# A change to a kernel

A Trainium2 kernel in Tile for eight cores. Each change is traced through the code before it is run; then its result is given, and at the end why.

## The inputs

From the reference program:

~~~python
kernel_name = 'mk_recurrent_d1_jaxref_r4_507147'
~~~

The reference program's inputs, by name, type and shape, before any split over the cores:

~~~text
L0_attn_x: bfloat16 [8, 1024, 256]
L0_attn_input_weights: bfloat16 [256, 256]
L0_attn_xis: bfloat16 [256]
L0_attn_proj_matrix: bfloat16 [256, 256]
L0_ffn_w1_w: bfloat16 [1024, 256]
L0_ffn_w1_s: bfloat16 [1024]
L0_ffn_w2_w: bfloat16 [1024, 256]
L0_ffn_w2_s: bfloat16 [1024]
L0_ffn_h1_w: bfloat16 [1024, 1024]
L0_ffn_h1_s: bfloat16 [1024]
L0_ffn_h2_w: bfloat16 [1024, 1024]
L0_ffn_h2_s: bfloat16 [1024]
L0_ffn_w3_w: bfloat16 [256, 1024]
L0_ffn_w3_s: bfloat16 [256]
~~~

## The kernel

This version passes the check below.

~~~python
import math
import concourse.bass as bass
from concourse import mybir
from concourse.libnrt import logical_to_physical_core_id
from concourse.masks import make_identity
from concourse.replica_groups import get_dma_mask_from_physical
BF = mybir.dt.bfloat16
F32 = mybir.dt.float32
ACT = mybir.ActivationFunctionType
ALU = mybir.AluOpType
ET = mybir.EngineType
CORES = ("core_a", "core_b", "hbm")
CHUNKS = [[0, 1], [2, 3], [4], [5], [6], [7]]
XI = [[0, 1, 2, 3], [4, 6, 5, 7]]
A11, A12, NA22, S1, S2, S3, S4 = range(7)
def input_shard_spec():
    return {
        "L0_attn_x": (CORES, None, None),
        "L0_ffn_h1_w": (("core_a", "core_b"), "hbm"),
        "L0_ffn_h2_w": (("core_a", "core_b"), "hbm"),
        "L0_ffn_h2_s": (("core_a", "core_b"),),
        "L0_ffn_w3_w": (None, CORES),
        "L0_attn_input_weights": (CORES, None),
    }
def kernel(tc, ins, outs):
    nc = tc.nc
    x, out = ins["L0_attn_x"], outs[0]
    w1, w2 = ins["L0_ffn_w1_w"], ins["L0_ffn_w2_w"]
    h1w, h2w, w3 = ins["L0_ffn_h1_w"], ins["L0_ffn_h2_w"], ins["L0_ffn_w3_w"]
    xis = ins["L0_attn_xis"]
    V, G, S, PE = nc.vector, nc.gpsimd, nc.scalar, nc.tensor
    with (
        tc.sbuf_pool(name="const", bufs=1) as cp,
        tc.sbuf_pool(name="work", bufs=2) as wp,
        tc.psum_pool(name="ps", bufs=8) as pp,
    ):
        def ps_f32():
            return pp.tile([128, 512], F32, name="ps", tag="ps")
        def ps_bf():
            return pp.tile([128, 1024], BF, name="psb", tag="ps")
        def flat(ap):
            return ap.rearrange("p a b -> p (a b)")
        ident = cp.tile([128, 128], BF, name="ident")
        x_sb = cp.tile([128, 8, 256], BF, name="x_sb")
        w12_sb = cp.tile([128, 8, 512], BF, name="w12_sb", tag="hB0")
        w12v = w12_sb[:].rearrange("p (a b) n -> p a (b n)", a=4)
        w1_sb, w2_sb = (w12v[:, q, :].rearrange("p (t d) -> p t d", t=4) for q in (0, 1))
        w1T, w2T = (w12v[:, q, :].rearrange("p (k c) -> p k c", k=2) for q in (2, 3))
        wl_sb = cp.tile([128, 2, 128], BF, name="wl_sb")
        pj_sb = cp.tile([128, 512], BF, name="pj_sb")
        iw_sb = cp.tile([32, 256], BF, name="iw_sb")
        h1_sb = cp.tile([128, 1024], BF, name="h1_sb", tag="h1_sb")
        h2_sb = cp.tile([128, 1024], BF, name="h2_sb")
        w3_sb = cp.tile([128, 2, 128], BF, name="w3_sb")
        sca_sb = cp.tile([16, 128], BF, name="sca_sb")
        scb_sb = cp.tile([12, 128], BF, name="scb_sb")
        xis_bc = cp.tile([128, 256], BF, name="xis_bc")
        xv = x[0].rearrange("(p i) d -> p i d", i=8)
        w1v = w1.rearrange("(t p) d -> p t d", p=128)
        w2v = w2.rearrange("(t p) d -> p t d", p=128)
        nc.sync.dma_start(out=x_sb[:, 0:2, :], in_=xv[:, 0:2, :])
        S.dma_start(out=x_sb[:, 2:4, :], in_=xv[:, 2:4, :])
        nc.sync.dma_start(out=w1_sb[:, 0:4, :], in_=w1v[:, 0:4, :])
        S.dma_start(out=w2_sb[:, 0:4, :], in_=w2v[:, 0:4, :])
        S.dma_start(out=x_sb[:, 4:8, :], in_=xv[:, 4:8, :])
        pid = nc.sync.partition_id()
        for q, w in enumerate((w1, w2)):
            nc.sync.dma_start(out=wl_sb[:, q, :], in_=w[bass.ds((pid // 2) * 128 + 512, 128), bass.ds((pid % 2) * 128, 128)])
        nc.sync.dma_start(out=sca_sb[0:8, :], in_=ins["L0_ffn_w1_s"].rearrange("(t p) -> t p", p=128))
        nc.sync.dma_start(out=sca_sb[8:16, :], in_=ins["L0_ffn_w2_s"].rearrange("(t p) -> t p", p=128))
        def load_blocks(dst, src, bs=range(4)):
            sv = src.rearrange("(g c) (k b r) -> b c k g r", c=32, b=4, r=32)
            for b in bs:
                nc.sync.dma_start(
                    out=dst[32 * b : 32 * b + 32, :].rearrange("c (k g r) -> c k g r", r=32, k=sv.shape[2]),
                    in_=sv[b],
                )
        load_blocks(h1_sb, h1w)
        load_blocks(pj_sb, ins["L0_attn_proj_matrix"])
        nc.sync.dma_start(out=iw_sb[:], in_=ins["L0_attn_input_weights"][:, :])
        zero = cp.tile([128, 512], BF, name="zero", tag="zero")
        V.memset(zero[:], 0.0)
        make_identity(nc, ident[:])
        dummy = cp.tile([128, 1], F32, name="dummy")
        eps = cp.tile([128, 1], F32, name="eps")
        V.memset(eps[:], 1e-5)
        nmr = cp.tile([128, 4], F32, name="nmr")
        mhalf = cp.tile([128, 4], F32, name="mhalf")
        V.memset(mhalf[:], -0.5)
        S.activation(dummy[:], zero[:, 0:1], ACT.Sqrt)
        mineW = cp.tile([128, 256], BF, name="mineW")
        evW = cp.tile([128, 8, 256], BF, name="evW", tag="evW")
        pjT = cp.tile([128, 2, 256], BF, name="pjT")
        iwT = cp.tile([128, 2, 32], BF, name="iwT")
        mine = [cp.tile([128, 1792 + 320 * l], BF, name=f"mine{l}") for l in range(2)]
        ev = [cp.tile([128, 8, 1792 + 320 * l], BF, name=f"ev{l}") for l in range(2)]
        recv = [cp.tile([128, 7, 256 * len(c)], BF, name=f"recv{n}") for n, c in enumerate(CHUNKS)]
        sca = cp.tile([128, 16], F32, name="sca")
        scb = cp.tile([128, 12], F32, name="scb")
        bias2 = cp.tile([128, 2], F32, name="bias2")
        xn = cp.tile([128, 8, 512], BF, name="xn", tag="hB1")
        y_sb = [cp.tile([128, 256 * len(c)], BF, name=f"y{n}") for n, c in enumerate(CHUNKS)]
        xnT_all = cp.tile([128, 4, 512], BF, name="xnT", tag="xw")
        xnT = [xnT_all[:, 2 * g : 2 * g + 2, :] for g in range(2)]
        nbc = [cp.tile([128, 512], F32, name=f"nbc{g}", tag=f"nbc{g}") for g in range(2)]
        nhc = cp.tile([128, 2], F32, name="nhc")
        feat = [cp.tile([128, 2, 512], BF, name=f"feat{g}") for g in range(2)]
        s_sb = [cp.tile([128, 4, 256], BF, name=f"s{g}") for g in range(2)]
        hA = [cp.tile([128, 8, 512], BF, name=f"hA{g}", tag=f"hA{g}") for g in range(2)]
        def tr(ps_ap, in_ap):
            n = in_ap.shape[0]
            PE.transpose(ps_ap, in_ap, ident[:n, :n])
        mvs, rss = [], []
        sts = {}
        def ln_bn(t):
            sts[t] = wp.tile([128, 6], F32, name=f"st{t}", bufs=1)
            V.bn_stats(sts[t][:], x_sb[:, t, :])
        def ln_rstd(g, i0=0, i1=4, eng=S):
            if i0 == 0:
                mvs.append(cp.tile([128, 4, 2], F32, name=f"mv{g}"))
                rss.append(cp.tile([128, 4], F32, name=f"rs{g}"))
            for i in range(i0, i1):
                V.bn_aggr(mvs[g][:, i, :], sts[4 * g + i][:])
            if eng is S:
                S.activation(rss[g][:, i0:i1], mvs[g][:, i0:i1, 1], ACT.Sqrt, bias=eps[:])
            else:
                eng.tensor_scalar(rss[g][:, i0:i1], mvs[g][:, i0:i1, 1], 1e-5, None, ALU.add)
                eng.tensor_tensor(rss[g][:, i0:i1], rss[g][:, i0:i1], mhalf[:, i0:i1], ALU.pow)
        def ln_recip(g, i0=0, i1=4):
            V.reciprocal(rss[g][:, i0:i1], rss[g][:, i0:i1])
        def ln_norm(g, i, eng):
            mv, rs = mvs[g], rss[g]
            o, xi = xn[:, 4 * g + i, 0:256], x_sb[:, 4 * g + i, :]
            if eng is S:
                S.activation(o, xi, ACT.Identity, scale=rs[:, i : i + 1], bias=nmr[:, i : i + 1])
            else:
                eng.tensor_scalar(o, xi, mv[:, i, 0:1], rs[:, i : i + 1], ALU.subtract, ALU.mult)
        def xn_transpose(g, eng, i0=0, i1=4):
            n = i1 - i0
            ps = ps_bf()
            for i in range(n):
                for kt in range(2):
                    tr(ps[:, (kt * n + i) * 128 : (kt * n + i + 1) * 128],
                       xn[:, XI[g][i0 + i], kt * 128 : (kt + 1) * 128])
            o = xnT[g][:, :, i0 * 128 : i1 * 128]
            iv = ps[:, 0 : 256 * n].rearrange("p (a b) -> p a b", a=2)
            if eng is S:
                S.copy(o, iv)
            else:
                V.tensor_copy(o, iv)
        def w_transpose(src, dst):
            for h in range(2):
                ps = ps_bf()
                iv = ps[:, 0:512].rearrange("p (a b) -> p a b", a=2)
                for kt in range(2):
                    for i in range(2):
                        tr(iv[:, kt, i * 128 : (i + 1) * 128], src[:, 2 * h + i, kt * 128 : (kt + 1) * 128])
                S.copy(dst[:, :, 256 * h : 256 * h + 256], iv)
        def w_gather():
            ps = ps_bf()
            for q in range(2):
                tr(ps[:, q * 128 : (q + 1) * 128], wl_sb[:, q, :])
            V.tensor_copy(mineW[:], ps[:, 0:256])
            cc.remote_dma_broadcast_einops(evW[:], mineW[:], remote_sem=cc.sems[-1], repeat="R p f -> S p R f")
        raws = {}
        def h_transpose(l, src):
            ps = ps_bf()
            for k in range(4):
                for h in range(2):
                    o = (2 * k + h) * 128
                    tr(ps[:, o : o + 128], src[:, h, k * 128 : (k + 1) * 128])
            raws[l] = cp.tile([128, 1024], BF, name=f"raw{l}", tag="raw")
            V.tensor_copy(raws[l][:], ps[:])
        def h_pieces(l, eng):
            m = mine[l][:, 0:1792].rearrange("p (a b) -> p a b", a=7)
            def blkv(b):
                return m[:, b, :].rearrange("p (k c) -> p k c", k=2)
            rv = raws[l][:].rearrange("p (j c h r) -> p h c j r", j=2, c=2, h=2)
            a11, a12, a21, a22 = rv[:, 0, 0], rv[:, 0, 1], rv[:, 1, 0], rv[:, 1, 1]
            if l:
                eng.tensor_copy(blkv(A11), a11)
                eng.tensor_copy(blkv(A12), a12)
                eng.tensor_scalar(blkv(NA22), a22, -1.0, None, ALU.mult)
            else:
                S.copy(blkv(A11), a11)
                S.copy(blkv(A12), a12)
                S.mul(blkv(NA22), a22, -1.0)
            eng.tensor_tensor(blkv(S1), a21, a22, ALU.add)
            eng.tensor_tensor(blkv(S3), a11, a21, ALU.subtract)
            eng.tensor_tensor(blkv(S2), blkv(S1), a11, ALU.subtract)
            eng.tensor_tensor(blkv(S4), a12, blkv(S2), ALU.subtract)
        def stage1_mm(g, i):
            pab = ps_f32(), ps_f32()
            for q in range(2):
                for kt in range(2):
                    if i < 4:
                        w = (w1T, w2T)[q][:, kt, i * 128 : (i + 1) * 128]
                    else:
                        w = evW[:, 2 * i - 8 + kt, q * 128 : (q + 1) * 128]
                    PE.matmul(pab[q][:], w, xnT[g][:, kt, :], start=kt == 0, stop=kt == 1)
            return pab
        def stage1_half(i, pab, h):
            pab = pab or (ps_f32(), ps_f32())
            o = slice(256 * h, 256 * h + 256)
            for q in range(2):
                for kt in range(2):
                    PE.matmul(pab[q][:, o], (w1T, w2T)[q][:, kt, i * 128 : (i + 1) * 128], xnT[0][:, kt, o],
                              start=h == 0 and kt == 0, stop=kt == 1, skip_group_check=True)
            return pab
        def stage1_post(g, i, pab):
            pa, pb = pab
            sil = wp.tile([128, 512], F32, name="sil", bufs=2)
            S.activation(sil[:], pa[:], ACT.Silu, scale=sca[:, i : i + 1])
            V.scalar_tensor_tensor(hA[g][:, i, :], pb[:], sca[:, 8 + i : 9 + i], sil[:], ALU.mult, ALU.mult)
        def stage1_tile(g, i):
            stage1_post(g, i, stage1_mm(g, i))
        Ts = {}
        def t_tiles(key):
            Ts[key] = [wp.tile([128, 4, 256], BF, name=f"T{n}") for n in range(4)]
        def t_ops(key, src, k0):
            t1, t2, t3, t4 = (t[:, k0 : k0 + 2, :] for t in Ts[key])
            sv = src[:].rearrange("p (k h) n -> p h k n", h=2)[:, :, k0 : k0 + 2, :]
            b11, b12, b21, b22 = sv[:, 0, :, 0:256], sv[:, 0, :, 256:512], sv[:, 1, :, 0:256], sv[:, 1, :, 256:512]
            G.tensor_tensor(t1, b12, b11, ALU.subtract)
            G.tensor_tensor(t2, b22, t1, ALU.subtract)
            G.tensor_tensor(t3, b22, b12, ALU.subtract)
            G.tensor_tensor(t4, t2, b21, ALU.subtract)
        def unit(l, g, src, dst, key, ts, c0, w, fin=False, early=None, keep=None):
            n = len(ts)
            T1, T2, T3, T4 = (t[:, :, c0 : c0 + w] for t in Ts[key])
            sv = src[:].rearrange("p (k h) n -> p h k n", h=2)
            B11, B21 = sv[:, 0, :, c0 : c0 + w], sv[:, 1, :, c0 : c0 + w]
            B22 = sv[:, 1, :, 256 + c0 : 256 + c0 + w]
            P, Q, R, W = ps_f32(), ps_f32(), ps_f32(), ps_f32()
            e = ev[l][:, :, 0:1792].rearrange("p r (b k c) -> p r b k c", b=7, k=2)
            def mm(bank, blk, rhs, first, tis=None):
                for ti, t in enumerate(ts if tis is None else tis):
                    for kt in range(4):
                        PE.matmul(bank[:, ti * w : (ti + 1) * w], e[:, 2 * t + kt // 2, blk, kt % 2, :],
                                  rhs[:, kt, :], start=first and ti == 0 and kt == 0, stop=True,
                                  skip_group_check=True)
            def act(half, c, ap, tis=None):
                if l:
                    a, b = (0, n) if tis is None else (tis[0], tis[-1] + 1)
                    o = dst[:].rearrange("p (k h) n -> p h k n", h=2)[:, half, ts[a] : ts[b - 1] + 1, c + c0 : c + c0 + w]
                    S.activation(o, ap[:, a * w : b * w].rearrange("p (k n) -> p k n", k=b - a), ACT.Gelu)
                    return
                for ti, t in enumerate(ts):
                    if tis is None or ti in tis:
                        j = 2 * t + half
                        S.activation(dst[:, j, c + c0 : c + c0 + w], ap[:, ti * w : (ti + 1) * w], ACT.Gelu,
                                     scale=scb[:, j : j + 1])
            m1 = wp.tile([128, 512], F32, name="m1", bufs=1)
            u2 = wp.tile([128, 512], F32, name="u2")
            u3 = keep or wp.tile([128, 512], F32, name="u3", bufs=1)
            c22 = wp.tile([128, 512], F32, name="c22", bufs=1)
            mm(P, A11, B11, True)
            if fin:
                S.copy(m1[:], P[:])
            else:
                V.tensor_copy(m1[:], P[:])
            mm(Q, S2, T2, True)
            V.tensor_tensor(u2[:], Q[:], m1[:], ALU.add)
            if early:
                early()
            if fin:
                yield
            mm(P, A12, B21, False)
            act(0, 0, P)
            yield
            mm(Q, S3, T3, False)
            V.tensor_tensor(u3[:], Q[:], m1[:], ALU.add)
            yield
            parts = [(0, 2), (2, 3), (3, 4)] if fin else [(0, n)]
            def q22():
                mm(R, S1, T1, True)
                V.tensor_tensor(c22[:], R[:], u3[:], ALU.add)
                act(1, 256, c22)
                if fin:
                    V.tensor_tensor(u2[:], R[:], u2[:], ALU.add)
            def q21():
                mm(W, NA22, T4, True)
                c = wp.tile([128, 512], F32, name="m1", bufs=1) if fin else u3
                V.tensor_tensor(c[:], W[:], u3[:], ALU.add)
                act(1, 0, c)
            (q21 if fin else q22)()
            yield
            if fin:
                q22()
            elif not keep:
                q21()
            yield
            for a, b in parts:
                r = ps_f32() if fin else R
                mm(r, S4, B22, fin, ts[a:b])
                for h in range(1 if fin else 2):
                    k = b - a if fin else (b - a) // 2
                    o = a + h * k
                    V.tensor_tensor(u2[:, o * w : (o + k) * w], r[:, h * k * w : (h + 1) * k * w],
                                    u2[:, o * w : (o + k) * w], ALU.add)
                    act(0, 256, u2, range(o, o + k))
                if fin:
                    yield
        def quarter_left():
            sl = cp.tile([128, 4, 2, 2, 128], BF, name="sl", tag="evW")
            a11, a12, a21, a22 = quarter_blocks()
            V.tensor_tensor(sl[:, 0], a21, a22, ALU.add)
            V.tensor_tensor(sl[:, 1], sl[:, 0], a11, ALU.subtract)
            V.tensor_tensor(sl[:, 2], a11, a21, ALU.subtract)
            V.tensor_tensor(sl[:, 3], a12, sl[:, 1], ALU.subtract)
            return sl
        def quarter_blocks():
            e = ev[0][:, :, NA22 * 256 : NA22 * 256 + 256].rearrange(
                "p (i t j) (k c) -> p i j t k c", i=2, t=2, k=2)
            return e[:, 0, 0], e[:, 0, 1], e[:, 1, 0], e[:, 1, 1]
        def quarter_right(key, eng):
            tl = cp.tile([128, 4, 2, 128], BF, name="tl", tag="h1_sb")
            b11, b12, b21, b22 = quarter_tokens(key)
            eng.tensor_tensor(tl[:, 0], b12, b11, ALU.subtract)
            eng.tensor_tensor(tl[:, 1], b22, tl[:, 0], ALU.subtract)
            eng.tensor_tensor(tl[:, 2], b22, b12, ALU.subtract)
            eng.tensor_tensor(tl[:, 3], tl[:, 1], b21, ALU.subtract)
            return tl
        def quarter_tokens(key):
            t4 = Ts[key][3]
            return [t4[:, 2 * k : 2 * k + 2, 128 * j : 128 * j + 128] for k in range(2) for j in range(2)]
        def quarters(dst, key, sl, tl, us, fill):
            a11, a12, a21, a22 = quarter_blocks()
            b11, b12, b21, b22 = quarter_tokens(key)
            ta = cp.tile([128, 512], F32, name="qa", tag="nbc1")
            tb = wp.tile([128, 512], F32, name="c22", bufs=1)
            m1, u2, u3 = ta[:, 0:256], ta[:, 256:512], tb[:, 0:256]
            def mm(bank, lhs, rhs, first):
                for t in range(2):
                    for k in range(2):
                        PE.matmul(bank[:, t * 128 : (t + 1) * 128], lhs[:, t, k, :], rhs[:, k, :],
                                  start=first and t == 0 and k == 0, stop=True, skip_group_check=True)
            def v(ap):
                return ap.rearrange("p (t n) -> p t n", t=2)
            def uq(i, j):
                return v(us[i][:])[:, :, 128 * j : 128 * j + 128]
            def act(i, j):
                for t in range(2):
                    o = 4 * i + 2 * t + 1
                    S.activation(dst[:, o, 128 * j : 128 * j + 128], uq(i, j)[:, t, :], ACT.Gelu, scale=scb[:, o : o + 1])
            X, Y, Z, W = ps_f32(), ps_f32(), ps_f32(), ps_f32()
            mm(X, a11, b11, True)
            S.copy(m1, X[:, 0:256])
            mm(Y, sl[:, 1], tl[:, 1], True)
            V.tensor_tensor(u2, Y[:, 0:256], m1, ALU.add)
            mm(Z, sl[:, 0], tl[:, 0], True)
            mm(W, a22, tl[:, 3], True)
            fill()
            mm(X, a12, b21, False)
            V.tensor_tensor(uq(0, 0), v(X[:, 0:256]), uq(0, 0), ALU.add)
            act(0, 0)
            mm(Y, sl[:, 2], tl[:, 2], False)
            V.tensor_tensor(u3, Y[:, 0:256], m1, ALU.add)
            V.tensor_tensor(uq(1, 1), v(u3), uq(1, 1), ALU.add)
            V.tensor_tensor(uq(1, 1), v(Z[:, 0:256]), uq(1, 1), ALU.add)
            act(1, 1)
            def rest():
                mm(Z, sl[:, 3], b22, False)
                V.tensor_tensor(uq(1, 0), v(u3), uq(1, 0), ALU.add)
                V.tensor_tensor(uq(1, 0), uq(1, 0), v(W[:, 0:256]), ALU.subtract)
                act(1, 0)
                V.tensor_tensor(uq(0, 1), v(u2), uq(0, 1), ALU.add)
                V.tensor_tensor(uq(0, 1), v(Z[:, 0:256]), uq(0, 1), ALU.add)
                act(0, 1)
            return rest
        def run_keep(*a, early, keep):
            u = unit(*a, early=early, keep=keep)
            for _ in range(4):
                next(u)
            return lambda: next(u, None)
        def run(*a, mid=(), early=None):
            for n, _ in enumerate(unit(*a, early=early)):
                if n < len(mid):
                    mid[n]()
        def norms(g):
            nn = cp.tile([128, 4], F32, name=f"nn{g}")
            nd = tc.dram_tile([4, 128], F32, name=f"nd{g}")
            o, i0, i1 = nn[:], mvs[g][:, :, 1], rss[g][:]
            if g:
                o = o.rearrange("p (a b) -> p a b", a=2)
                i0, i1 = (i.rearrange("p (b a) -> p a b", a=2) for i in (i0, i1))
            G.tensor_tensor(o, i0, i1, ALU.mult)
            G.tensor_tensor(o, o, i1, ALU.mult)
            nc.sync.dma_start(out=nd[:].rearrange("i p -> p i"), in_=nn[:])
            return nd
        def feats(g):
            for r in range(2):
                ps = ps_f32()
                for kt in range(2):
                    PE.matmul(ps[:], pjT[:, kt, r * 128 : (r + 1) * 128], xnT[g][:, kt, :],
                              start=kt == 0, stop=kt == 1)
                V.scalar_tensor_tensor(ps[:], nbc[g][:], nhc[:, r : r + 1], ps[:], ALU.mult, ALU.add)
                S.activation(feat[g][:, r, :], ps[:], ACT.Exp, scale=scb[:, 8 + r : 9 + r])
        def attn(g):
            for t2 in range(2):
                ps = ps_f32()
                for t in range(2):
                    for r in range(2):
                        PE.matmul(ps[:, t * 256 : (t + 1) * 256],
                                  feat[g][:, r, (2 * t2 + t) * 128 : (2 * t2 + t + 1) * 128],
                                  ev[1][:, :, 2048 + 32 * r : 2080 + 32 * r], start=r == 0, stop=r == 1)
                V.tensor_copy(flat(s_sb[g][:, 2 * t2 : 2 * t2 + 2, :]), ps[:])
        EVEN, ODD = (0, 2, 4, 6), (1, 3, 5, 7)
        def last_mm(t, hsrc, ks, ps=None, d0=0, d1=256):
            first = ps is None
            if first:
                ps = ps_f32()
            for n, kt in enumerate(ks):
                PE.matmul(ps[:, d0:d1], hsrc[:, kt, t * 128 : (t + 1) * 128],
                          ev[1][:, kt, 1792 + d0 : 1792 + d1],
                          start=first and n == 0, stop=not first and n == len(ks) - 1, skip_group_check=True)
            return ps
        def last_th(ps, d0=0, d1=256):
            th = wp.tile([128, d1 - d0], F32, name=f"th{d1 - d0}")
            S.activation(th[:], ps[:, d0:d1], ACT.Tanh, scale=0.5)
            return th
        def last_qq(g, t, ps, th, d0=0, d1=256):
            qq = wp.tile([128, d1 - d0], F32, name=f"qq{d1 - d0}")
            V.tensor_tensor(qq[:], ps[:, d0:d1], s_sb[g][:, t, d0:d1], ALU.mult)
            return th, qq, d0, d1
        def last_a(g, t, ps, d0=0, d1=256):
            return last_qq(g, t, ps, last_th(ps, d0, d1), d0, d1)
        def last_b(g, t, tq):
            th, qq, d0, d1 = tq
            sg = wp.tile([128, d1 - d0], BF, name=f"sg{d1 - d0}")
            V.scalar_tensor_tensor(sg[:], th[:], 1.0, qq[:], ALU.add, ALU.mult)
            return sg, d0, d1
        def last_c(g, t, sgd):
            sg, d0, d1 = sgd
            tt = XI[g][t]
            n = next(n for n, c in enumerate(CHUNKS) if tt in c)
            o = CHUNKS[n].index(tt) * 256
            V.tensor_tensor(y_sb[n][:, o + d0 : o + d1], sg[:], x_sb[:, tt, d0:d1], ALU.add)
        def last2_a(g, tiles, hsrc):
            pss = [last_mm(t, hsrc, ODD, last_mm(t, hsrc, EVEN)) for t in tiles]
            return [last_a(g, t, ps) for t, ps in zip(tiles, pss)]
        def last2_b(g, tiles, tqs):
            sgs = [last_b(g, t, tq) for t, tq in zip(tiles, tqs)]
            for t, sg in zip(tiles, sgs):
                last_c(g, t, sg)
        def left_ops(key, src, k0, eng):
            s1, s2, s3, s4 = (t[:, k0 : k0 + 2, :] for t in Ts[key])
            sv = src[:].rearrange("p (k h) (i n) -> p i h k n", h=2, i=2)[:, :, :, k0 : k0 + 2, :]
            a11, a12, a21, a22 = sv[:, 0, 0], sv[:, 0, 1], sv[:, 1, 0], sv[:, 1, 1]
            eng.tensor_tensor(s1, a21, a22, ALU.add)
            eng.tensor_tensor(s2, s1, a11, ALU.subtract)
            G.tensor_tensor(s3, a11, a21, ALU.subtract)
            G.tensor_tensor(s4, a12, s2, ALU.subtract)
        def w3_quarters():
            wv = ev[1][:, :, 1792:2048].rearrange("p (k h) (c n) -> p h c k n", h=2, c=2)
            return wv[:, 0, 0], wv[:, 0, 1], wv[:, 1, 0], wv[:, 1, 1]
        def w3_ops():
            tw = cp.tile([128, 4, 4, 128], BF, name="tw", tag="xw")
            b11, b12, b21, b22 = w3_quarters()
            G.tensor_tensor(tw[:, 0], b12, b11, ALU.subtract)
            G.tensor_tensor(tw[:, 1], b22, tw[:, 0], ALU.subtract)
            G.tensor_tensor(tw[:, 2], b22, b12, ALU.subtract)
            G.tensor_tensor(tw[:, 3], tw[:, 1], b21, ALU.subtract)
            return tw
        def last_unit(key, src, tw):
            S1, S2, S3, S4 = (t[:] for t in Ts[key])
            sv = src[:].rearrange("p (k h) (i n) -> p i h k n", h=2, i=2)
            b11, b12, b21, b22 = w3_quarters()
            def mm(bank, lhs, rhs, first):
                for t in range(2):
                    for kt in range(4):
                        PE.matmul(bank[:, t * 128 : (t + 1) * 128], lhs[:, kt, t * 128 : (t + 1) * 128], rhs[:, kt, :],
                                  start=first and t == 0 and kt == 0, stop=True, skip_group_check=True)
            def post(i, k, c):
                def v(ap):
                    return ap.rearrange("p (t n) -> p t n", t=2)
                th = wp.tile([128, 256], F32, name="th256")
                S.activation(th[:], c, ACT.Tanh, scale=0.5)
                qq = wp.tile([128, 256], F32, name="qq256")
                sg = wp.tile([128, 256], BF, name="sg256")
                tt, dd = slice(2 * i, 2 * i + 2), slice(128 * k, 128 * k + 128)
                V.tensor_tensor(v(qq[:]), v(c), s_sb[0][:, tt, dd], ALU.mult)
                def rest():
                    V.scalar_tensor_tensor(sg[:], th[:], 1.0, qq[:], ALU.add, ALU.mult)
                    V.tensor_tensor(v(y_sb[i][:])[:, :, dd], v(sg[:]), x_sb[:, tt, dd], ALU.add)
                return rest
            P = ps_f32()
            tmp = [wp.tile([128, 512], F32, name="sil", bufs=2) for _ in range(2)]
            m1, u2, u3, c22 = (t[:, o : o + 256] for t in tmp for o in (0, 256))
            mm(P, sv[:, 0, 0], b11, True)
            S.copy(m1, P[:, 0:256])
            yield
            mm(P, sv[:, 0, 1], b21, False)
            rest = post(0, 0, P[:, 0:256])
            Q = ps_f32()
            mm(Q, S2, tw[:, 1], True)
            V.tensor_tensor(u2, Q[:, 0:256], m1, ALU.add)
            yield
            rest()
            mm(Q, S3, tw[:, 2], False)
            V.tensor_tensor(u3, Q[:, 0:256], m1, ALU.add)
            yield
            R = ps_f32()
            mm(R, S1, tw[:, 0], True)
            V.tensor_tensor(c22, R[:, 0:256], u3, ALU.add)
            rest = post(1, 1, c22)
            W = ps_f32()
            mm(W, sv[:, 1, 1], tw[:, 3], True)
            V.tensor_tensor(m1, u3, W[:, 0:256], ALU.subtract)
            rest()
            rest = post(1, 0, m1)
            yield
            mm(R, S4, b22, False)
            V.tensor_tensor(u2, R[:, 0:256], u2, ALU.add)
            rest()
            rest = post(0, 1, u2)
            yield
            rest()
        with tc.collective(
            replica_groups=[list(range(8))],
            shared_outs=[evW[:]] + [e[:] for e in ev] + [r[:] for r in recv],
            sems=3 + len(CHUNKS),
        ) as cc:
            def gather(l):
                cc.remote_dma_broadcast_einops(
                    ev[l][:], mine[l][:], remote_sem=cc.sems[l],
                    repeat="R p f -> S p R f",
                )
            def gather_wait(l):
                cc.wait_inc(cc.sems[l], 16, acquire=[ev[l][:]])
            def send(cs):
                for arm in tc.SwitchCoreId([ET.Pool]):
                    r = arm.logical % 8
                    dst = logical_to_physical_core_id(arm.logical - r, arm.node_id_4)
                    inc = 0
                    for q in range(1, 8):
                        src = logical_to_physical_core_id(arm.logical - r + q, arm.node_id_4)
                        inc += get_dma_mask_from_physical(src, dst).bit_count()
                    for c in cs:
                        if r:
                            cc.remote_dma(
                                recv[c][:, r - 1, :], y_sb[c][:], remote_sem=cc.sems[2 + c],
                                pid=dst % 8, routing_id=arm.pa.rid,
                                dma_engine_mask=get_dma_mask_from_physical(int(arm) % 128, dst),
                            )
                        else:
                            cc.wait_inc(cc.sems[2 + c], inc, acquire=[recv[c][:]])
            def store(cs):
                for own in (True, False):
                    for c in cs:
                        n = len(CHUNKS[c])
                        t0 = CHUNKS[c][0]
                        ov = out.rearrange("r (p i) d -> p r i d", i=8)[:, :, t0 : t0 + n, :]
                        if own:
                            nc.sync.dma_start(out=ov[:, 0], in_=y_sb[c][:].rearrange("p (i d) -> p i d", i=n),
                                              cond=pid == 0)
                        else:
                            nc.sync.dma_start(out=ov[:, 1:8],
                                              in_=recv[c][:].rearrange("p r (i d) -> p r i d", i=n),
                                              cond=pid == 0)
            with tc.manual_schedule(engines={ET.PE, ET.Activation, ET.DVE, ET.Pool}):
                ps = ps_f32()
                for i in range(7):
                    PE.matmul(ps[:], zero[:, 0:128], zero[:], start=True, stop=True)
                G.dma_start(out=scb_sb[0:8, :], in_=ins["L0_ffn_h1_s"].rearrange("(t p) -> t p", p=128))
                G.dma_start(out=scb_sb[8:10, :], in_=xis.rearrange("(t p) -> t p", p=128))
                G.dma_start(out=scb_sb[10:12, :], in_=ins["L0_ffn_w3_s"].rearrange("(t p) -> t p", p=128))
                G.dma_start(out=w3_sb[:], in_=w3.rearrange("(t p) k -> p t k", p=128))
                G.dma_start(out=xis_bc[:], in_=xis.rearrange("(o d) -> o d", o=1).to_broadcast([128, 256]))
                ln_bn(0)
                ln_bn(1)
                ln_rstd(0, 0, 2)
                ln_bn(2)
                ln_bn(3)
                ln_rstd(0, 2, 4)
                ln_recip(0, 0, 2)
                ln_norm(0, 0, V)
                ln_norm(0, 1, V)
                ln_recip(0, 2, 4)
                ln_norm(0, 2, V)
                ln_norm(0, 3, V)
                w_transpose(w1_sb, w1T)
                xn_transpose(0, V, 0, 2)
                w_transpose(w2_sb, w2T)
                w_gather()
                xn_transpose(0, V, 2, 4)
                pst = ps_bf()
                S.activation(dummy[:], zero[:, 0:1], ACT.Silu)
                m0 = stage1_half(0, None, 0)
                m1 = stage1_half(1, None, 0)
                tr(pst[:, :16], sca_sb[:])
                for t in range(4, 8):
                    ln_bn(t)
                    if t == 5:
                        V.tensor_copy(sca[:], pst[:, :16])
                nds = [norms(0)]
                ln_rstd(1, eng=G)
                G.tensor_tensor(nmr[:], mvs[1][:, :, 0], rss[1][:], ALU.mult)
                G.tensor_scalar(nmr[:], nmr[:], -1.0, None, ALU.mult)
                nds.append(norms(1))
                hs_bc = cp.tile([128, 512], BF, name="hs_bc", tag="zero")[:, 0:256]
                load_blocks(h2_sb, h2w, range(3))
                nc.sync.dma_start(out=hs_bc, in_=ins["L0_ffn_h2_s"].rearrange("(o d) -> o d", o=1).to_broadcast([128, 256]))
                for g in range(2):
                    nc.sync.dma_start(
                        out=nbc[g][:], in_=nds[g][:].rearrange("(o i) p -> o (i p)", o=1).to_broadcast([128, 512])
                    )
                load_blocks(h2_sb, h2w, range(3, 4))
                stage1_half(0, m0, 1)
                stage1_half(1, m1, 1)
                m2 = stage1_mm(0, 2)
                stage1_post(0, 0, m0)
                raws[0] = cp.tile([128, 1024], BF, name="raw0", tag="raw")
                V.transpose(raws[0][:], h1_sb[:])
                stage1_post(0, 1, m1)
                stage1_post(0, 2, m2)
                for i in range(2):
                    ln_norm(1, i, V)
                for i in range(2, 4):
                    ln_norm(1, i, S)
                stage1_tile(0, 3)
                h_pieces(0, G)
                gather(0)
                iwsq = cp.tile([128, 2, 32], BF, name="iwsq")
                cc.wait_inc(cc.sems[-1], 16, acquire=[evW[:]])
                stage1_tile(0, 4)
                pst = ps_bf()
                tr(pst[:, :12], scb_sb[:])
                for kt in range(2):
                    tr(pst[:, 64 + kt * 32 : 96 + kt * 32], iw_sb[:, kt * 128 : (kt + 1) * 128])
                V.tensor_copy(scb[:], pst[:, :12])
                V.tensor_copy(flat(iwT[:]), pst[:, 64:128])
                V.tensor_scalar(bias2[:], scb[:, 8:10], 2.0, -math.log(512.0), ALU.mult, ALU.add)
                V.tensor_scalar(nhc[:], scb[:, 8:10], -128.0, None, ALU.mult)
                m5 = stage1_mm(0, 5)
                xn_transpose(1, S)
                stage1_post(0, 5, m5)
                stage1_tile(0, 6)
                stage1_tile(0, 7)
                t_tiles("A0")
                for i in range(8):
                    stage1_tile(1, i)
                    if i == 0:
                        t_ops("A0", hA[0], 0)
                        t_ops("A0", hA[0], 2)
                    if i == 0:
                        V.transpose(flat(pjT[:]), pj_sb[:])
                        V.scalar_tensor_tensor(iwsq[:], iwT[:], -0.5, iwT[:], ALU.mult, ALU.mult)
                        V.tensor_tensor(iwsq[:, 0, :], iwsq[:, 0, :], iwsq[:, 1, :], ALU.add)
                for t in range(2):
                    G.tensor_scalar(w3_sb[:, t, :], w3_sb[:, t, :], scb[:, 10 + t : 11 + t], None, ALU.mult)
                t_tiles("A1")
                t_ops("A1", hA[1], 0)
                t_ops("A1", hA[1], 2)
                gather_wait(0)
                hB = [cp.tile([128, 8, 512], BF, name=f"hB{g}", tag=f"hB{g}") for g in range(2)]
                ps = ps_f32()
                for r in range(2):
                    o = ps[:, r * 32 : (r + 1) * 32]
                    for kt in range(2):
                        PE.matmul(o, pjT[:, kt, r * 128 : (r + 1) * 128], iwT[:, kt, :], start=kt == 0, stop=False)
                    PE.matmul(o, xis_bc[:, r * 128 : (r + 1) * 128], iwsq[:, 0, :], start=False, stop=True)
                for r in range(2):
                    S.activation(mine[1][:, 2048 + 32 * r : 2080 + 32 * r], ps[:, r * 32 : (r + 1) * 32], ACT.Exp,
                                 scale=scb[:, 8 + r : 9 + r], bias=bias2[:, r : r + 1])
                feats(0)
                U0, U1, ALL = (0, 1), (2, 3), (0, 1, 2, 3)
                def early():
                    feats(1)
                    ps = ps_bf()
                    for t in range(2):
                        tr(ps[:, t * 128 : (t + 1) * 128], w3_sb[:, t, :])
                    V.tensor_copy(mine[1][:, 1792:2048], ps[:, 0:256])
                ua = cp.tile([128, 512], F32, name="ua", tag="nbc0")
                c12 = run_keep(0, 0, hA[0], hB[0], "A0", U0, 0, 256, early=early, keep=ua)
                sl = quarter_left()
                tl = quarter_right("A0", V)
                def early(c12=c12):
                    c12()
                    raws[1] = cp.tile([128, 1024], BF, name="raw1", tag="raw")
                    V.transpose(raws[1][:], h2_sb[:])
                    rv = raws[1][:].rearrange("p (k o) -> p k o", k=4)
                    sv = hs_bc.rearrange("p (k o) -> p k o", k=1).to_broadcast([128, 4, 256])
                    V.tensor_tensor(rv, rv, sv, ALU.mult)
                ub = wp.tile([128, 512], F32, name="u3", bufs=1)
                c12 = run_keep(0, 0, hA[0], hB[0], "A0", U1, 0, 256, early=early, keep=ub)
                h_pieces(1, G)
                gather(1)
                rest = quarters(hB[0], "A0", sl, tl, (ua, ub), c12)
                ua = cp.tile([128, 512], F32, name="ua", tag="nbc0")
                c12 = run_keep(0, 1, hA[1], hB[1], "A1", U0, 0, 256, early=rest, keep=ua)
                tl = quarter_right("A1", V)
                t_tiles("B0")
                t_ops("B0", hB[0], 0)
                t_ops("B0", hB[0], 2)
                ub = wp.tile([128, 512], F32, name="u3", bufs=1)
                c12 = run_keep(0, 1, hA[1], hB[1], "A1", U1, 0, 256, early=c12, keep=ub)
                rest = quarters(hB[1], "A1", sl, tl, (ua, ub), c12)
                gather_wait(1)
                hC = [cp.tile([128, 8, 512], BF, name=f"hC{g}", tag=f"hA{g}") for g in range(2)]
                run(1, 0, hB[0], hC[0], "B0", U0, 0, 256, early=rest, mid=[lambda: None, lambda: None, lambda: attn(0)])
                t_tiles("B1")
                t_ops("B1", hB[1], 0)
                t_ops("B1", hB[1], 2)
                tw = w3_ops()
                t_tiles("S0")
                left_ops("S0", hC[0], 0, G)
                run(1, 0, hB[0], hC[0], "B0", U1, 0, 256, mid=[lambda: None, lambda: None, lambda: attn(1)])
                ua = unit(1, 1, hB[1], hC[1], "B1", ALL, 0, 128)
                ub = unit(1, 1, hB[1], hC[1], "B1", ALL, 128, 128, True)
                lu = last_unit("S0", hC[0], tw)
                next(ua)
                left_ops("S0", hC[0], 2, V)
                next(lu)
                next(ua)
                next(lu)
                next(ua)
                next(lu)
                next(ua)
                next(lu)
                next(ua, None)
                next(lu)
                next(ub)
                next(lu, None)
                last2_b(1, (0,), last2_a(1, (0,), hC[1]))
                next(ub)
                (t5,) = last2_a(1, (2,), hC[1])
                next(ub)
                s5 = last_b(1, 2, t5)
                next(ub)
                last_c(1, 2, s5)
                next(ub)
                p1 = last_mm(1, hC[1], EVEN)
                th1 = last_th(last_mm(1, hC[1], ODD, p1))
                next(ub)
                next(ub)
                next(ub)
                q1 = last_qq(1, 1, p1, th1)
                p3 = last_mm(3, hC[1], ODD, None, 0, 128)
                p4 = last_mm(3, hC[1], ODD, None, 128, 256)
                s1 = last_b(1, 1, q1)
                last_c(1, 1, s1)
                q3 = last_a(1, 3, last_mm(3, hC[1], EVEN, p3, 0, 128), 0, 128)
                q4 = last_a(1, 3, last_mm(3, hC[1], EVEN, p4, 128, 256), 128, 256)
                s3 = last_b(1, 3, q3)
                s4 = last_b(1, 3, q4)
                last_c(1, 3, s3)
                last_c(1, 3, s4)
            for cs in ([1], [0], [2, 3], [4, 5]):
                send(cs)
                for c in [cs] if cs[0] > 3 else [[c] for c in cs]:
                    store(c)
~~~

## The check

Each version is built for the chip and then run in the instruction-level simulator with its race detector on. The run must end, and the outputs must be finite and agree with the reference within bounds. A version can fail by a data race, a semaphore race, a deadlock, NaN or inf, wrong values, a read of memory that it has not written, or a refusal by the build. The simulator fills memory that was never written with NaN and refuses most reads of bytes that still belong to an earlier tile. Tile gives a tile its slot at its first write; tiles of one tag take their slots in the order in which the code first writes them, while other ready work may be reordered; a deadlock over slots is found when the kernel is built. The race detector takes semaphore waits and drains, with what follows from them, as order. Queue order serves between TensorE's matmuls and transposes, except in the row-tile case below; on another engine it does not order a compute instruction's write after an earlier compute instruction's read, whatever the distance. It also counts as data races, when nothing orders them, two engines on one PSUM bank and 32-partition quadrant, reads included; two matmuls from different row tiles of one tiling mode into one bank and quadrant; and two Pool instructions in which different Q7 cores both read or both write the same 16 partitions, the cores being counted from each operand's start partition. A wait on an engine's compute instruction covers its earlier compute instructions. Most reads of SBUF or PSUM bytes last written under another tensor's name are refused, padding included.

## Change 1, to the kernel above

~~~diff
--- before.py
+++ after.py
@@ -50,7 +50,7 @@
         pj_sb = cp.tile([128, 512], BF, name="pj_sb")
         iw_sb = cp.tile([32, 256], BF, name="iw_sb")
         h1_sb = cp.tile([128, 1024], BF, name="h1_sb", tag="h1_sb")
-        h2_sb = cp.tile([128, 1024], BF, name="h2_sb")
+        h2_sb = cp.tile([128, 1024], BF, name="h2_sb", tag="h2_sb")
         w3_sb = cp.tile([128, 2, 128], BF, name="w3_sb")
         sca_sb = cp.tile([16, 128], BF, name="sca_sb")
         scb_sb = cp.tile([12, 128], BF, name="scb_sb")
@@ -301,13 +301,13 @@
                     act(0, 256, u2, range(o, o + k))
                 if fin:
                     yield
-        def quarter_left():
+        def quarter_left(eng):
             sl = cp.tile([128, 4, 2, 2, 128], BF, name="sl", tag="evW")
             a11, a12, a21, a22 = quarter_blocks()
-            V.tensor_tensor(sl[:, 0], a21, a22, ALU.add)
-            V.tensor_tensor(sl[:, 1], sl[:, 0], a11, ALU.subtract)
-            V.tensor_tensor(sl[:, 2], a11, a21, ALU.subtract)
-            V.tensor_tensor(sl[:, 3], a12, sl[:, 1], ALU.subtract)
+            eng.tensor_tensor(sl[:, 0], a21, a22, ALU.add)
+            eng.tensor_tensor(sl[:, 1], sl[:, 0], a11, ALU.subtract)
+            eng.tensor_tensor(sl[:, 2], a11, a21, ALU.subtract)
+            eng.tensor_tensor(sl[:, 3], a12, sl[:, 1], ALU.subtract)
             return sl
         def quarter_blocks():
             e = ev[0][:, :, NA22 * 256 : NA22 * 256 + 256].rearrange(
@@ -351,15 +351,16 @@
             mm(Z, sl[:, 0], tl[:, 0], True)
             mm(W, a22, tl[:, 3], True)
             fill()
-            mm(X, a12, b21, False)
-            V.tensor_tensor(uq(0, 0), v(X[:, 0:256]), uq(0, 0), ALU.add)
-            act(0, 0)
-            mm(Y, sl[:, 2], tl[:, 2], False)
-            V.tensor_tensor(u3, Y[:, 0:256], m1, ALU.add)
-            V.tensor_tensor(uq(1, 1), v(u3), uq(1, 1), ALU.add)
-            V.tensor_tensor(uq(1, 1), v(Z[:, 0:256]), uq(1, 1), ALU.add)
-            act(1, 1)
-            def rest():
+            def second():
+                mm(X, a12, b21, False)
+                V.tensor_tensor(uq(0, 0), v(X[:, 0:256]), uq(0, 0), ALU.add)
+                act(0, 0)
+                mm(Y, sl[:, 2], tl[:, 2], False)
+                V.tensor_tensor(u3, Y[:, 0:256], m1, ALU.add)
+                V.tensor_tensor(uq(1, 1), v(u3), uq(1, 1), ALU.add)
+                V.tensor_tensor(uq(1, 1), v(Z[:, 0:256]), uq(1, 1), ALU.add)
+                act(1, 1)
+            def third():
                 mm(Z, sl[:, 3], b22, False)
                 V.tensor_tensor(uq(1, 0), v(u3), uq(1, 0), ALU.add)
                 V.tensor_tensor(uq(1, 0), uq(1, 0), v(W[:, 0:256]), ALU.subtract)
@@ -367,11 +368,13 @@
                 V.tensor_tensor(uq(0, 1), v(u2), uq(0, 1), ALU.add)
                 V.tensor_tensor(uq(0, 1), v(Z[:, 0:256]), uq(0, 1), ALU.add)
                 act(0, 1)
-            return rest
-        def run_keep(*a, early, keep):
+            return second, third
+        def run_keep(*a, early, keep, mid=None):
             u = unit(*a, early=early, keep=keep)
-            for _ in range(4):
+            for n in range(4):
                 next(u)
+                if n == 1 and mid:
+                    mid()
             return lambda: next(u, None)
         def run(*a, mid=(), early=None):
             for n, _ in enumerate(unit(*a, early=early)):
@@ -673,7 +676,7 @@
                     V.tensor_copy(mine[1][:, 1792:2048], ps[:, 0:256])
                 ua = cp.tile([128, 512], F32, name="ua", tag="nbc0")
                 c12 = run_keep(0, 0, hA[0], hB[0], "A0", U0, 0, 256, early=early, keep=ua)
-                sl = quarter_left()
+                sl = quarter_left(G)
                 tl = quarter_right("A0", V)
                 def early(c12=c12):
                     c12()
@@ -686,19 +689,19 @@
                 c12 = run_keep(0, 0, hA[0], hB[0], "A0", U1, 0, 256, early=early, keep=ub)
                 h_pieces(1, G)
                 gather(1)
-                rest = quarters(hB[0], "A0", sl, tl, (ua, ub), c12)
-                ua = cp.tile([128, 512], F32, name="ua", tag="nbc0")
-                c12 = run_keep(0, 1, hA[1], hB[1], "A1", U0, 0, 256, early=rest, keep=ua)
+                second, third = quarters(hB[0], "A0", sl, tl, (ua, ub), c12)
+                ua = cp.tile([128, 512], F32, name="ua", tag="h2_sb")
+                c12 = run_keep(0, 1, hA[1], hB[1], "A1", U0, 0, 256, early=second, mid=third, keep=ua)
                 tl = quarter_right("A1", V)
                 t_tiles("B0")
                 t_ops("B0", hB[0], 0)
                 t_ops("B0", hB[0], 2)
                 ub = wp.tile([128, 512], F32, name="u3", bufs=1)
                 c12 = run_keep(0, 1, hA[1], hB[1], "A1", U1, 0, 256, early=c12, keep=ub)
-                rest = quarters(hB[1], "A1", sl, tl, (ua, ub), c12)
+                second, third = quarters(hB[1], "A1", sl, tl, (ua, ub), c12)
                 gather_wait(1)
                 hC = [cp.tile([128, 8, 512], BF, name=f"hC{g}", tag=f"hA{g}") for g in range(2)]
-                run(1, 0, hB[0], hC[0], "B0", U0, 0, 256, early=rest, mid=[lambda: None, lambda: None, lambda: attn(0)])
+                run(1, 0, hB[0], hC[0], "B0", U0, 0, 256, early=second, mid=[lambda: None, third, lambda: attn(0)])
                 t_tiles("B1")
                 t_ops("B1", hB[1], 0)
                 t_ops("B1", hB[1], 2)
~~~

### Trace

1. The diff, hunk by hunk.
 - `h2_sb` gets an explicit tag "h2_sb"; [128,1024] BF, 2048 bytes per partition, one slot of `cp`.
 - `quarter_left(eng)`: four ops that write `sl` (tag "evW") move to a chosen engine.
 - `quarters`: the tail becomes two closures, `second` (banks X, Y, Z; `u3` in `tb`; `uq(0,0)`, `uq(1,1)`) and `third` (banks Z, W; `u2`, `u3`; `uq(1,0)`, `uq(0,1)`).
 - `run_keep` gains `mid`, called after its second `next`.
 - The call becomes `quarter_left(G)`.
 - First use: `second` as `early`, `third` as `mid`, and the second `ua` moves from "nbc0" to "h2_sb".
 - Second use: `run(1, 0, ..., early=second, mid=[lambda: None, third, lambda: attn(0)])`.

2. `h2_sb` and the new `ua`. The last read of `h2_sb` is `V.transpose(raws[1][:], h2_sb[:])`, inside `early` of the unit for hA[0], U1. The new `ua` is 512 × 4 = 2048 bytes, equal to 1024 × 2. Its first write is `V.tensor_tensor(u3[:], Q[:], m1[:], ALU.add)` in the following unit, where `u3 = keep`. All 512 columns are written (n = 2, w = 256). The slot is free by then, and no byte is left under the old name.

3. `quarter_left(G)`. Are the operands legal on GpSimd? `ev[0]` and `sl` are SBUF tiles in BF, and the Trainium skill bars GpSimd from PSUM. The dependencies `sl[:,0]` to `sl[:,1]` to `sl[:,3]` go through tiles that Tile tracks with semaphores, and each operand covers the same 128 partitions, so each Q7 core stays on its own 16. `sl` takes the slot of `evW`, whose last reads are the stage1 matmuls with i from 4 to 7, long issued.

4. Where do the yields of a non-fin `unit` fall? Yield 1 follows `act(0, 0, P)`. Yield 2 follows `mm(Q, S3, T3, False)` and the write of `u3`. Yield 3 follows `q22()`, and yield 4 follows `q21()` or nothing when `keep` is set. Thus `n == 1` in `run_keep`, and index 1 of `mid` in `run`, both mean: after `u3` has been written and before `q22` writes `c22` and R.

5. PSUM banks in the first use. Live at `third`, at most: X, Y, Z, W of the quarters and P, Q of the new unit, six. The previous unit's R ended in `fill()`. The new R is first written in `q22`, after `third`. At most seven of eight are held. In the second use the order is X, Y, Z, W, P, Q, then `third`, then R, then two tiles of `attn(0)`, then the unit's W. That also fits in eight.

6. `tb` has tag "c22" with `bufs=1`. Its first write is now in `second` (`u3`), and its last reads are in `third`. The next unit's `c22` is first written in `q22`, after `third` in both uses. The previous unit's `c22` was read by `act(1, 256, c22)` before that. The order closes.

7. `ta`, tag "nbc1", holds `m1` and `u2`. The first is last read in `third` of the first use; the second `qa` is first written in the second `quarters` call, later. `nbc[1]` was last read in `feats(1)`. This also closes.

8. `us` in the first use. `uq(1,0)` and `uq(0,1)` are read by `third` from `ub` (name "u3", `bufs=1`) and the first `ua` ("nbc0"). The unit running meanwhile has `keep=ua` on "h2_sb", so `u3 = keep or wp.tile(...)` creates no "u3" tile there. The second `ub` is first written in the U1 unit that follows, after `third`. No clash.

9. `us` in the second use. `ub` is now the second `ub = wp.tile([128, 512], F32, name="u3", bufs=1)`. `third` reads and writes it with `V.tensor_tensor(uq(1, 0), v(u3), uq(1, 0), ALU.add)`. The unit running meanwhile is `run(1, 0, hB[0], hC[0], "B0", U0, ...)`, and `run` passes no `keep`. So `u3 = keep or wp.tile([128, 512], F32, name="u3", bufs=1)` takes a new tile of the same pool and name, with one slot. Tags here follow the name: the kernel passes "u3", "c22" and "m1" again in separate places with `bufs=1` so as to share.

10. The order on VectorE within that run:
 - `m1` copy, `u2` add, then `second` (reads `uq(0,0)` of `ua`, `uq(1,1)` of `ub`);
 - yield 1, index 0, nothing;
 - `mm(Q, S3, T3, False)`, then `V.tensor_tensor(u3[:], Q[:], m1[:], ALU.add)`: first write of the new "u3" tile;
 - yield 2, index 1, `third`: VectorE ops on `ub`, then `act(1, 0)` on ScalarE reading `ub`.
 
 The new tile needs the one slot at its first write. That slot belongs to `ub` until its last accessors, which are `third`'s ops, later on the same engine.

11. Does anything let `third` overtake? The block is `tc.manual_schedule(engines={ET.PE, ET.Activation, ET.DVE, ET.Pool})`, which lists VectorE and ScalarE, so their code order is taken to stand. The write of `u3` waits for `third`'s accesses of `ub`, and the VectorE ops among these stand behind that write in the VectorE queue. Before the change the whole of `rest` ran in `early`, ahead of the `u3` write, so the slot was already free. No semaphore value can break this cycle, since it does not depend on timing.

12. Remaining places. `hB[0]` columns written by the first `third` are read by `t_ops("B0", hB[0], 0)` and `t_ops("B0", hB[0], 2)` after that `run_keep` returns. `hB[1]` columns written by the second `third` are read by `t_ops("B1", ...)` after the run. `tl`, tag "h1_sb", is used only at `mm(Z, tl[:, 0])`, `mm(Y, tl[:, 1])`, `mm(W, tl[:, 3])` and `mm(Y, tl[:, 2])`; the next `quarter_right` comes after `second`. The tokens b22 read by `third` are in `Ts["A0"][3]`, and `t_tiles("B0")` follows that `third`. In the second use "A1" is read by `third`, while "B1" tiles come after the run.

13. Weighing. The first use is sound because `ua` moved to its own slot. The second use leaves one "u3" slot wanted by a write that precedes the last reads of its holder on the same in-order engine. This is certain if the manual order stands, and the build, which finds deadlocks over slots, should meet it before any simulation. The remaining doubt is whether the builder could advance `third` past that write. The forecast is a deadlock.

Verdict before the run: it deadlocks (chance of passing: 7 in 100).

### Result

The version deadlocked.

~~~text
concourse.bass_interp.DeadlockException: Deadlock detected!
Tile u3_951 (needed by I-1004, InstTensorTensor from kernel.py::272) is waiting for a slot of tag 'u3' (without tag= or offset=, a tile's tag is its name) of pool 'work' (bufs=1); all of that tag's slots are held by u3_838.
If the tiles on a line above must be live at the same time, raise bufs= for their tag or give some of them another tag.
Core 0, ins I-1009, InstTensorTensor from kernel.py::365 deadlocked waiting for instruction I-1004, InstTensorTensor from kernel.py::272 to start in instruction I-1009
Core 0, ins I-1010, InstTensorTensor from kernel.py::366 deadlocked waiting for instruction I-1009, InstTensorTensor from kernel.py::365 to complete in instruction I-1010
Core 0, ins I-1011, InstActivation from kernel.py::345 deadlocked waiting for instruction I-1010, InstTensorTensor from kernel.py::366 to complete in instruction I-1011
Core 0, ins I-1012, InstActivation from kernel.py::345 deadlocked waiting for instruction I-1010, InstTensorTensor from kernel.py::366 to complete in instruction I-1012
Core 0, ins I-1012, InstActivation from kernel.py::345 deadlocked waiting for instruction I-1011, InstActivation from kernel.py::345 to start in instruction I-1012
Core 0, ins I-1013, InstTensorTensor from kernel.py::368 deadlocked waiting for instruction I-1010, InstTensorTensor from kernel.py::366 to start in instruction I-1013
Core 0, ins I-1014, InstTensorTensor from kernel.py::369 deadlocked waiting for instruction I-1013, InstTensorTensor from kernel.py::368 to complete in instruction I-1014
Core 0, ins I-1015, InstActivation from kernel.py::345 deadlocked waiting for instruction I-1014, InstTensorTensor from kernel.py::369 to complete in instruction I-1015
Core 0, ins I-1015, InstActivation from kernel.py::345 deadlocked waiting for instruction I-1012, InstActivation from kernel.py::345 to start in instruction I-1015
Core 0, ins I-1016, InstActivation from kernels/tile_own_fa3
~~~

## Trying a fix

Steps 9 to 11 found it: u3_951 is the B0/U0 unit's `u3`, first written by I-1004; u3_838 is the second `ub`, still used by I-1009 and I-1010 in `third`. That `ub` needs another slot; "nbc0" is idle once the first `third` ends.

~~~diff
--- before.py
+++ after.py
@@ -697,5 +697,5 @@
                 t_ops("B0", hB[0], 0)
                 t_ops("B0", hB[0], 2)
-                ub = wp.tile([128, 512], F32, name="u3", bufs=1)
+                ub = cp.tile([128, 512], F32, name="ub", tag="nbc0")
                 c12 = run_keep(0, 1, hA[1], hB[1], "A1", U1, 0, 256, early=c12, keep=ub)
                 second, third = quarters(hB[1], "A1", sl, tl, (ua, ub), c12)
~~~

The first `ua` on "nbc0" is last used in the first `third`, before the U1 unit writes the new `ub`. The B0 unit then finds "u3" free, since the first `ub` also ended there. Both tiles take 2048 bytes per partition, so no space is added. X, Y, Z, W, P, Q and R make seven banks at most. A second fault hidden behind the deadlock, in the moved closures or the GpSimd ops, is the remaining risk, and a modest one. Chance of passing: 90 in 100.

The patched version passed the check.

The run confirms that moving the second `ub` to "nbc0" cures the deadlock, and that the deadlock hid no second fault that this check finds; the patched version was not run on a chip. The patch cures the fault and keeps every part of change 1. It adds no tile space, and the code shows no other place to mend. One pass of the whole does not prove the move to GpSimd, or any other hunk, on its own.

## Why change 1 failed

A tile needs its slot at its first write, and with `bufs=1` that write waits for every use of the tile before it. Without `tag=` or `offset=` a tile's tag is its name, as the message states, so the `u3` of a unit run without `keep` competes with any `ub` named "u3".

In the kernel before the change, all of `rest` ran as `early`, ahead of the unit's `u3` write, so no use of the second `ub` stood behind that write.

Change 1 put `third`, with its VectorE ops on `uq(1, 0)` of the second `ub`, behind the `u3` write of the B0 unit in the VectorE queue. The write waits for the uses of `ub` to end, and those uses wait for the write to start.

On a chip. The build stops while the instructions are being ordered, so no program exists and nothing reaches a chip.

The trace in hindsight. The forecast of a deadlock was right. Steps 9 to 11 decided it.

Step 10 says the last accessors of `ub` are "`third`'s ops, later on the same engine", and step 13 repeats "the last reads of its holder on the same in-order engine". In fact its last reads are the two `S.activation` calls of `act(1, 0)` on ScalarE. The cycle stands because the VectorE ops of `third` on `uq(1, 0)`, which those reads wait for, are behind the new tile's first write.

The message settles step 13's doubt: `third` was not advanced past the write. It also confirms step 9's reading that tags follow the name. The patched version passed, which bears out steps 5 to 8 and 12 for this check.

To carry over. When part of a closure is deferred into a later yield of a generator, list each tile that the deferred part still uses and check that none of these uses stands behind, or otherwise waits for, the first write of a later tile that must take the same slot. With one slot that is the next tile of the tag, tiles without `tag=` or `offset=` sharing by name; the wait may also run through other engines.
